# A change to a kernel

A Trainium2 kernel in Tile for eight cores. Each change is traced through the code before it is run; then its result is given, and at the end why.

## The inputs

From the reference program:

~~~python
kernel_name = 'mk_recurrent_d1_jaxref_r2_4894c2'
_drawn_inputs = setup_float32
def setup_float32(seed: int=0):
    np.random.seed(seed)
    _w = jnp.asarray
    def _L0_attn_setup():
        import jax, jax.numpy as jnp
        import numpy as np
        LN_EPS = 1e-05
        key = jax.random.key(0)
        ks = jax.random.split(key, 5)
        B, S, E, H = (4, 512, 512, 16)
        sd = E ** (-0.5)
        return {'x': jax.random.normal(ks[0], (B, S, E), jnp.float32), 'Wq': jax.random.normal(ks[1], (E, E), jnp.float32) * sd, 'Wk': jax.random.normal(ks[2], (E, E), jnp.float32) * sd, 'Wv': jax.random.normal(ks[3], (E, E), jnp.float32) * sd, 'bias_table': jax.random.normal(ks[4], (2 * S - 1, H), jnp.float32) * 0.02, 'ln_gamma': jnp.ones((E,), jnp.float32), 'ln_beta': jnp.zeros((E,), jnp.float32)}
    _L0_attn_in = _L0_attn_setup()
    def _L0_ffn_setup():
        import jax, jax.numpy as jnp
        import numpy as np
        import math
        BETA = 0.9
        THRESHOLD = 1.0
        NUM_STEPS = 5
        ALPHA = 2.0
        @jax.custom_vjp
        def spike_fn(u):
            return (u > 0).astype(u.dtype)
        def _spike_fwd(u):
            return (spike_fn(u), u)
        def _spike_bwd(u, g):
            s = jnp.pi / 2.0 * ALPHA * u
            return (g * (ALPHA / 2.0) / (1.0 + s * s),)
        spike_fn.defvjp(_spike_fwd, _spike_bwd)
        key = jax.random.key(0)
        k1, k2, k3 = jax.random.split(key, 3)
        n_embd = 512
        x = jax.random.normal(k1, (4, 1024, n_embd), dtype=jnp.float32)
        W_fc = jax.random.normal(k2, (4 * n_embd, n_embd), dtype=jnp.float32) / math.sqrt(n_embd)
        W_proj = jax.random.normal(k3, (n_embd, 4 * n_embd), dtype=jnp.float32) / math.sqrt(4 * n_embd)
        return {'x': x, 'W_fc': W_fc, 'W_proj': W_proj}
    _L0_ffn_in = _L0_ffn_setup()
    _d = {'L0_attn_x': _L0_attn_in['x'], 'L0_attn_Wq': _L0_attn_in['Wq'], 'L0_attn_Wk': _L0_attn_in['Wk'], 'L0_attn_Wv': _L0_attn_in['Wv'], 'L0_attn_bias_table': _L0_attn_in['bias_table'], 'L0_attn_ln_gamma': _L0_attn_in['ln_gamma'], 'L0_attn_ln_beta': _L0_attn_in['ln_beta'], 'L0_ffn_W_fc': _L0_ffn_in['W_fc'], 'L0_ffn_W_proj': _L0_ffn_in['W_proj']}
    _x0 = _d['L0_attn_x']
    _d['L0_attn_x'] = jax.random.normal(jax.random.fold_in(jax.random.key(0), 1), (8, 1024, 512), dtype=_x0.dtype)
    del _x0
    return _d
def setup_float32(seed=0):
    import zlib
    import numpy as np
    out = dict(_drawn_inputs(seed))
    spreads = {'L0_attn_ln_gamma': (1.0, 0.2), 'L0_attn_ln_beta': (0.0, 0.1)}
    factors = {'L0_attn_Wq': 6.036, 'L0_attn_Wk': 5.863}
    for name, (base, spread) in spreads.items():
        noise = np.random.default_rng([zlib.crc32(name.encode()), seed]).standard_normal(out[name].shape)
        drawn = base * np.exp(spread * noise) if base else spread * noise
        out[name] = jnp.asarray(drawn.astype(out[name].dtype))
    for name, factor in factors.items():
        out[name] = (out[name] * factor).astype(out[name].dtype)
    return out
def setup_inputs():
    return {k: jnp.asarray(v).astype(jnp.bfloat16) for k, v in setup_float32(0).items()}
~~~

## The kernel

This version passes the check below.

~~~python
import contextlib
from collections import deque
import numpy as np
import concourse.bass as bass
import concourse.tile as tile
from concourse import mybir
from concourse.masks import make_identity
BF = mybir.dt.bfloat16
F32 = mybir.dt.float32
I32 = mybir.dt.int32
U16 = mybir.dt.uint16
AF = mybir.ActivationFunctionType
ALU = mybir.AluOpType
PSUM = bass.MemoryType.PSUM
DRAM = bass.MemoryType.DRAM
S, E, H, D, F = 1024, 512, 16, 32, 2048
NB, EK, FT = 8, 4, 16
SCALE = E ** -0.5
LN_EPS = 1e-5
SHIFT = 4.0
SUM_LO, SUM_HI = 1e-30, 1e30
XW = 1152
TABW = 1280
ENGINES = [getattr(mybir.EngineType, e) for e in ("PE", "DVE", "Activation", "Pool", "SP")]
MESH = ("core_a", "core_b", "hbm")
def input_shard_spec():
    return {
        "L0_attn_x": (MESH, None, None),
        "L0_attn_Wq": (("core_a", "core_b"), "hbm"),
        "L0_attn_Wk": (("core_a", "core_b"), "hbm"),
        "L0_attn_Wv": (("core_a", "core_b"), "hbm"),
        "L0_ffn_W_fc": (MESH, None),
        "L0_ffn_W_proj": (None, MESH),
    }
def _spike_count(y):
    mem = np.float32(0.0)
    count = 0
    for _ in range(5):
        reset = np.float32(1.0) if mem - np.float32(1.0) > 0 else np.float32(0.0)
        mem = np.float32(np.float32(np.float32(0.9) * mem) + y) - reset
        count += int(mem - np.float32(1.0) > 0)
    return count
def _bf16(v):
    bits = np.asarray([v], np.float32).view(np.uint32)
    return ((bits + 0x8000) & 0xFFFF0000).astype(np.uint32).view(np.float32)[0]
def _spike_thresholds():
    found = []
    for k in range(1, 6):
        lo, hi = np.float32(0.0), np.float32(2.0)
        while np.nextafter(lo, hi) < hi:
            mid = np.float32((lo + hi) / np.float32(2.0))
            if _spike_count(mid) >= k:
                hi = mid
            else:
                lo = mid
        found.append(float(lo))
    return found
def kernel(tc, ins, outs):
    nc = tc.nc
    out = outs[0]
    x_in = ins["L0_attn_x"]
    groups = [list(range(8))]
    thresholds = _spike_thresholds()
    rises = []
    levels = [(k / 5.0) / (1.0 + np.exp(-k / 5.0)) for k in range(1, 6)]
    for level in levels:
        rises.append(float(_bf16(level - sum(rises))))
    with contextlib.ExitStack() as stack:
        pool = lambda name, bufs, **kw: stack.enter_context(tc.tile_pool(name=name, bufs=bufs, **kw))
        const = pool("const", 1)
        small = pool("small", 8)
        work = pool("work", 2)
        ppool = pool("p", 26)
        xtoep = pool("xtoep", 2)
        gat = pool("gat", 2)
        dram = pool("dram", 1, space=DRAM)
        sc_pool = pool("sc", 3, space=PSUM)
        misc_pool = pool("misc", 2, space=PSUM)
        def misc(shape, dt=F32):
            return misc_pool.tile(shape, dt, name="misc", tag="misc")
        x_sb = const.tile([128, NB, E], BF, name="x_sb")
        wsh = ppool.tile([128, 3, 256], BF, name="wsh", tag="p")
        for i, nm in enumerate("kqv"):
            nc.scalar.dma_start(out=wsh[:, i, :], in_=ins["L0_attn_W" + nm][:, :])
        for t in range(0, NB, 2):
            nc.sync.dma_start(out=x_sb[:, t:t + 2, :], in_=x_in[0, t * 128:(t + 2) * 128, :].rearrange("(a p) c -> p a c", p=128))
        tab = work.tile([128, 8, H], BF, name="tab", tag="tab", bufs=1)
        rows = 2 * 512 - 1
        nc.sync.dma_start(out=tab[:, 0:7, :], in_=ins["L0_attn_bias_table"][0:896, :].rearrange("(a p) h -> p a h", p=128))
        nc.sync.dma_start(out=tab[0:127, 7, :], in_=ins["L0_attn_bias_table"][896:rows, :])
        fsh = ppool.tile([128, 2, 512], BF, name="fsh", tag="p")
        nc.sync.dma_start(out=fsh[:], in_=ins["L0_ffn_W_fc"][:, :].rearrange("(i p) c -> p i c", p=128))
        psh = ppool.tile([128, 4, 256], BF, name="psh", tag="p")
        nc.sync.dma_start(out=psh[:], in_=ins["L0_ffn_W_proj"][:, :].rearrange("(a p) c -> p a c", p=128))
        gamma = const.tile([128, E], BF, name="gamma")
        beta = const.tile([128, E], BF, name="beta")
        for t, nm in ((gamma, "gamma"), (beta, "beta")):
            nc.sync.dma_start(out=t[:], in_=ins["L0_attn_ln_" + nm][:].unsqueeze(0).broadcast_to([128, E]))
        head = tc.manual_schedule(engines={mybir.EngineType.PE, mybir.EngineType.DVE, mybir.EngineType.Activation})
        head.__enter__()
        ident = const.tile([128, 128], BF, name="ident")
        make_identity(nc, ident[:])
        nexpo = const.tile([128, 1], F32, name="nexpo")
        nc.gpsimd.memset(nexpo[:], -0.5)
        flip = const.tile([128, 128], BF, name="flip")
        negone = const.tile([128, 128], BF, name="negone")
        nc.vector.memset(negone[:], -1.0 / D)
        blk = const.tile([128, 128], BF, name="blk")
        nc.vector.memset(blk[:], 0.0)
        for j in range(4):
            nc.vector.memset(blk[32 * j:32 * j + 32, 32 * j:32 * j + 32], 1.0)
        onecol = const.tile([128, 1], BF, name="onecol")
        nc.vector.memset(onecol[:], 1.0)
        def gather(dst, src):
            with tc.collective(replica_groups=groups, shared_outs=[dst], sems=1) as cc:
                (recv,) = cc.sems
                inc = cc.remote_dma_broadcast_einops(dst, src, remote_sem=recv, repeat="R p f -> S p R f")
                cc.wait_inc(recv, inc, acquire=[dst])
        wq_all = gat.tile([128, 6144], BF, name="wq_all", tag="big")
        wmine = ppool.tile([128, 3, 2, 128], BF, name="wmine", tag="p")
        ps = misc([128, 3, 2, 128], BF)
        for i in range(3):
            for j in range(2):
                nc.tensor.transpose(ps[:, i, j, :], wsh[:, i, j * 128:(j + 1) * 128], ident[:])
            if i == 1:
                nc.scalar.copy(wmine[:, 0:2], ps[:, 0:2])
        nc.scalar.copy(wmine[:, 2], ps[:, 2])
        wkq = wq_all[:, 0:4096].rearrange("p (r f) -> p r f", r=8)
        wv = wq_all[:, 4096:6144].rearrange("p (r f) -> p r f", r=8)
        gather(wkq, wmine[:, 0:2].rearrange("p i j c -> p (i j c)"))
        gather(wv, wmine[:, 2].rearrange("p j c -> p (j c)"))
        kqview = wkq.rearrange("p (a b) (i j c) -> p a b i j c", b=2, i=2, j=2)
        vview = wv.rearrange("p (a b) (j c) -> p a b j c", b=2, j=2)
        def wqkv(nm, g, e):
            return kqview[:, g, e // 2, "kq".index(nm), e % 2, :]
        xnT = const.tile([128, EK, S], BF, name="xnT")
        o_bias = const.tile([128, NB, E], BF, name="o_bias")
        xnR = o_bias[:].rearrange("p (e a) c -> p e (a c)", e=EK)
        def moments(src):
            st = small.tile([128, 6], F32, name="st", tag="st")
            nc.vector.bn_stats(st[:], src)
            return st
        def aggregate(st):
            mv = small.tile([128, 2], F32, name="mv", tag="mv")
            nc.vector.bn_aggr(mv[:], st[:])
            return mv
        def inv_std(mv):
            rstd = small.tile([128, 1], F32, name="rstd", tag="rstd")
            nc.vector.tensor_scalar(rstd[:], mv[:, 1:2], LN_EPS, None, op0=ALU.add)
            nc.gpsimd.tensor_tensor(rstd[:], rstd[:], nexpo[:], op=ALU.pow)
            return rstd
        def norm_in(t, mv, rstd):
            xn = work.tile([128, E], BF, name="xn", tag="xn")
            nc.vector.tensor_scalar(xn[:], x_sb[:, t, :], mv[:, 0:1], rstd[:], op0=ALU.subtract, op1=ALU.mult)
            cols = slice(t * 128, t * 128 + 128)
            ps = sc_pool.tile([128, EK, 128], F32, name="xr", tag="sc")
            for e in range(EK):
                nc.tensor.matmul(ps[:, e, :], xn[:, e * 128:(e + 1) * 128], flip[:], start=e == 0, stop=e == EK - 1)
            nc.scalar.copy(xnR[:, :, cols], ps[:])
            ps = misc([128, EK, 128], BF)
            for e in range(EK):
                nc.tensor.transpose(ps[:, e, :], xn[:, e * 128:(e + 1) * 128], ident[:])
            nc.scalar.copy(xnT[:, :, cols], ps[:])
        st, mvs, rst = {}, {}, {}
        def feed(t):
            if t < NB:
                st[t] = moments(x_sb[:, t, :])
            if t == 0:
                nc.vector.tensor_copy(flip[:], ident[:, ::-1])
            if 0 <= t - 1 < NB:
                mvs[t - 1] = aggregate(st[t - 1])
            if t >= 2:
                norm_in(t - 2, mvs[t - 2], rst[t - 2])
            if 0 <= t - 1 < NB:
                rst[t - 1] = inv_std(mvs[t - 1])
        for t in range(NB):
            feed(t)
        kT = const.tile([128, 4, S], BF, name="kT")
        qT = const.tile([128, 4, S], BF, name="qT")
        kvar = const.tile([128, 4], F32, name="kvar")
        SH = {}
        def proj_k(g):
            ssb = small.tile([128, 2], BF, name="ssb", tag="ssb")
            ss = small.tile([128, 2], F32, name="ss", tag="ss")
            for c in range(2):
                yield 1.05
                ps = misc([128, 512])
                for e in range(EK):
                    nc.tensor.matmul(ps[:], wqkv("k", g, e), xnR[:, e, c * 512:(c + 1) * 512], start=e == 0, stop=e == EK - 1)
                kc = kT[:, g, c * 512:(c + 1) * 512]
                junk = work.tile([128, 512], BF, name="qsq", tag="qsq")
                if g == 0 and c == 1:
                    nc.scalar.activation(junk[:], ps[:], AF.Square, accum_out=ss[:, c:c + 1])
                    nc.vector.tensor_copy(kc, ps[:])
                else:
                    nc.vector.tensor_copy(kc, ps[:])
                    nc.vector.scalar_tensor_tensor(junk[:], kc, 1.0, kc, op0=ALU.mult, op1=ALU.mult, accum_out=ss[:, c:c + 1])
                nc.vector.tensor_copy(ssb[:, c:c + 1], ss[:, c:c + 1])
            yield 0.1
            ps = misc([128, 1])
            for c in range(2):
                nc.tensor.matmul(ps[:], blk[:], ssb[:, c:c + 1], start=c == 0, stop=c == 1)
            nc.vector.tensor_scalar(kvar[:, g:g + 1], ps[:], SHIFT * SHIFT / (D * S), None, op0=ALU.mult)
        def proj_q(g, hf):
            yield 0.0
            yield 1.05
            cols = slice(hf * 512, hf * 512 + 512)
            ps = misc([128, 512])
            for e in range(EK):
                nc.tensor.matmul(ps[:], wqkv("q", g, e), xnT[:, e, cols], start=e == 0, stop=e == EK - 1)
            qsq = work.tile([128, 512], BF, name="qsq", tag="qsq")
            nc.vector.tensor_copy(qT[:, g, cols], ps[:])
            nc.vector.tensor_tensor(qsq[:], qT[:, g, cols], qT[:, g, cols], op=ALU.mult)
            yield 0.27
            ps2 = misc([128, 512])
            nc.tensor.matmul(ps2[:], blk[:], qsq[:], start=True, stop=True)
            sh = work.tile([128, 512], U16, name="shift", tag="shift", bufs=5)
            SH[(g, hf)] = sh[:].bitcast(BF)
            msq = work.tile([128, 512], BF, name="msq", tag="msq", bufs=1)
            nc.vector.tensor_scalar(msq[:], ps2[:], kvar[:, g:g + 1], None, op0=ALU.mult)
            half = work.tile([128, 512], U16, name="half", tag="half", bufs=1)
            nc.vector.tensor_scalar(half[:], msq[:].bitcast(U16), 1, None, op0=ALU.logical_shift_right)
            nc.vector.tensor_scalar(sh[:], half[:], float(0x1FBD), None, op0=ALU.add)
        V1 = const.tile([128, NB, H, 34], BF, name="V1")
        nc.gpsimd.memset(V1[:, :, :, 32:33], 1.0)
        def proj_v(tb):
            yield 1.05
            ps = misc([128, 512])
            for e in range(EK):
                nc.tensor.matmul(ps[:].rearrange("p (a c) -> p a c", a=4), xnR[:, e, tb * 128:(tb + 1) * 128],
                                 vview[:, :, e // 2, e % 2, :], start=e == 0, stop=e == EK - 1)
            nc.vector.tensor_copy(V1[:, tb, :, 0:32], ps[:].rearrange("p (h d) -> p h d", d=32))
        VP = []
        def prefix_v():
            yield 0.0
            Vp = gat.tile([128, NB - 1, E], BF, name="Vp", tag="big")
            VP.append(Vp)
            acc = ppool.tile([128, E], F32, name="vacc", tag="p")
            for i in range(7):
                v = V1[:, i, :, 0:32]
                av = acc[:].rearrange("p (h d) -> p h d", d=32)
                if i == 0:
                    nc.gpsimd.tensor_copy(av, v)
                else:
                    nc.gpsimd.tensor_tensor(av, av, v, op=ALU.add)
                nc.gpsimd.tensor_copy(Vp[:, i, :], acc[:])
        tabd = dram.tile([H, TABW], BF, name="tabd")
        def table():
            yield 0.6
            ps = misc([128, 8, 128], BF)
            for a in range(8):
                n = 128 if a < 7 else 127
                nc.tensor.transpose(ps[0:H, a, 0:n], tab[0:n, a, :], ident[0:n, 0:n])
            tabT = work.tile([H, TABW], BF, name="tabT", tag="tabT", bufs=1)
            flat = ps[0:H].rearrange("p a c -> p (a c)")
            nc.vector.tensor_copy(tabT[:, 0:rows], flat[:, 0:rows])
            nc.vector.tensor_copy(tabT[:, rows:TABW], flat[:, rows - 1:rows].broadcast_to([H, TABW - rows]))
            nc.sync.dma_start(out=tabd[:], in_=tabT[:])
        wfcT = const.tile([128, 8, EK * 256], BF, name="wfcT")
        wpT = const.tile([128, 8, 2 * E], BF, name="wpT")
        def share_fc():
            yield 1.0
            mine = ppool.tile([128, EK, 2, 128], BF, name="fmine", tag="p")
            for i in range(2):
                ps = misc([128, EK, 128], BF)
                for e in range(EK):
                    nc.tensor.transpose(ps[:, e, :], fsh[:, i, e * 128:(e + 1) * 128], ident[:])
                nc.vector.tensor_copy(mine[:, :, i, :], ps[:])
            gather(wfcT[:], mine[:].rearrange("p e i c -> p (e i c)"))
        def share_proj():
            yield 1.0
            mine = ppool.tile([128, 2, 4, 128], BF, name="pmine", tag="p")
            for i in range(2):
                ps = misc([128, 4, 128], BF)
                for a in range(4):
                    nc.tensor.transpose(ps[:, a, :], psh[:, a, i * 128:(i + 1) * 128], ident[:])
                nc.vector.tensor_copy(mine[:, i, :, :], ps[:])
            gather(wpT[:], mine[:].rearrange("p i a c -> p (i a c)"))
        o_sb = const.tile([128, NB, E], BF, name="o_sb")
        started = set()
        CHUNKS = [(0, 4), (4, 2), (6, 1), (7, 1)]
        LAST = NB - 1
        def heads_of(t, pr, sb0, nsb, npr=1):
            return t[:, sb0:sb0 + nsb, pr * 64:(pr + npr) * 64]
        def bias_pair(pr):
            ps = None
            for jj in range(2):
                h = pr * 2 + jj
                xt = xtoep.tile([128, XW], BF, name="xt", tag="xt")
                src = bass.AP(tabd.tensor, tabd.offset + h * TABW, [[1, 128], [1, XW]])
                nc.sync.dma_start(out=xt[:], in_=src)
                yield 0.9
                if jj == 0:
                    ps = misc([128, NB, 2, 32])
                for dd in range(0, -8, -1):
                    nb = NB + dd
                    nc.tensor.matmul(ps[:, 0:nb, jj, :], xt[:, (dd + 7) * 128:(dd + 8) * 128], V1[:, -dd:NB, h, 0:32],
                                     start=dd == 0, stop=False)
                nc.tensor.matmul(ps[:, 1:NB, jj, :], xt[:, 1024:1152], VP[0][:, :, h * 32:h * 32 + 32], start=False, stop=True)
            nc.vector.tensor_copy(o_bias[:, :, pr * 64:pr * 64 + 64], ps[:].rearrange("p s j d -> p s (j d)"))
            started.add(pr)
            for c, (sb0, nsb) in enumerate(CHUNKS):
                if (pr, c) in started:
                    ov = heads_of(o_sb, pr, sb0, nsb)
                    nc.gpsimd.tensor_tensor(ov, ov, heads_of(o_bias, pr, sb0, nsb), op=ALU.add)
        P = {}
        def burst(c, g, b):
            sb0, nsb = CHUNKS[c]
            hf, w, n = sb0 // 4, nsb * 128, 4 // nsb
            off = sb0 * 128 - hf * 512
            pp = [ppool.tile([128, 2, 512], BF, name="p", tag="p") for _ in range(2)]
            sc = [sc_pool.tile([128, 2, 512], F32, name="sc", tag="sc") for _ in range(2)]
            for i in range(n):
                tb = b * n + i
                P[(c, g, tb)] = [(p, i * w) for p in pp]
                for j in range(4):
                    r = slice(32 * j, 32 * j + 32)
                    nc.tensor.matmul(sc[j // 2][:, j % 2, i * w:(i + 1) * w], kT[r, g, tb * 128:(tb + 1) * 128],
                                     qT[r, g, sb0 * 128:sb0 * 128 + w], start=i == 0, stop=False, tile_position=(32 * j, 0))
            for j in range(4):
                r = slice(32 * j, 32 * j + 32)
                nc.tensor.matmul(sc[j // 2][:, j % 2, :].rearrange("p (n w) -> p n w", n=n), negone[r, :],
                                 SH[(g, hf)][r, off:off + w].unsqueeze(1).broadcast_to([32, n, w]),
                                 start=False, stop=True, tile_position=(32 * j, 0))
            for i in range(2):
                nc.scalar.activation(pp[i][:], sc[i][:], AF.Exp, scale=SCALE)
        rsum = const.tile([128, H, NB], F32, name="rsum")
        def pv(c, g, part, parts, late=False):
            sb0, nsb = CHUNKS[c]
            nh = 4 // parts
            h0 = g * 4 + part * nh
            ps = None
            for jj in range(nh):
                if jj * nsb % 4 == 0:
                    yield 0.85
                if ps is None:
                    ps = misc([128, nh, nsb, 33])
                j = part * nh + jj
                for sb in range(nsb):
                    for tb in range(NB):
                        p, o = P[(c, g, tb)][j // 2]
                        nc.tensor.matmul(ps[:, jj, sb, :], p[:, j % 2, o + sb * 128:o + (sb + 1) * 128], V1[:, tb, g * 4 + j, 0:33],
                                         start=tb == 0, stop=tb == NB - 1)
            rs = rsum[:, h0:h0 + nh, sb0:sb0 + nsb]
            nc.vector.tensor_copy(rs, ps[:, :, :, 32])
            rcp = small.tile([128, nh, nsb], F32, name="rcp", tag="rcp")
            nc.vector.reciprocal(rcp[:], rs)
            rb = rcp[:].unsqueeze(3).broadcast_to([128, nh, nsb, 32])
            prs = list(range(h0 // 2, (h0 + nh) // 2))
            ov = heads_of(o_sb, prs[0], sb0, nsb, len(prs)).rearrange("p s (j d) -> p j s d", j=nh)
            if all(pr in started for pr in prs):
                bv = heads_of(o_bias, prs[0], sb0, nsb, len(prs)).rearrange("p s (j d) -> p j s d", j=nh)
                tmp = work.tile([128, nh, nsb, 32], F32, name="tmp", tag="tmp")
                nc.vector.tensor_tensor(tmp[:], ps[:, :, :, 0:32], rb, op=ALU.mult)
                (nc.vector if late else nc.gpsimd).tensor_tensor(ov, bv, tmp[:], op=ALU.add)
            else:
                assert not any(pr in started for pr in prs)
                nc.vector.tensor_tensor(ov, ps[:, :, :, 0:32], rb, op=ALU.mult)
            for pr in prs:
                started.add((pr, c))
            if sb0 == LAST:
                nc.vector.bn_stats(last_st[:, g, :], o_sb[:, LAST, g * 128:g * 128 + 128])
        last_st = const.tile([128, 4, 6], F32, name="last_st")
        hT = {}
        def fc(hf, ft):
            yield 1.05
            if ft % 2 == 0:
                hT[(hf, ft // 2)] = ppool.tile([128, 2, 512], BF, name="hT", tag="p")
            ps = misc([128, 512])
            for e in range(EK):
                nc.tensor.matmul(ps[:], wfcT[:, ft // 2, e * 256 + (ft % 2) * 128:e * 256 + (ft % 2) * 128 + 128],
                                 xnT[:, e, hf * 512:hf * 512 + 512], start=e == 0, stop=e == EK - 1)
            u = work.tile([128, 512], BF, name="u", tag="u")
            dst = hT[(hf, ft // 2)][:, ft % 2, :]
            if hf == 1 and ft % 2 == 0:
                nc.scalar.activation(u[:], ps[:], AF.Relu)
                nc.vector.tensor_tensor(dst, u[:], u[:], op=ALU.mult)
            else:
                nc.vector.tensor_scalar(u[:], ps[:], 0.0, None, op0=ALU.max)
                (nc.vector if hf else nc.gpsimd).tensor_tensor(dst, u[:], u[:], op=ALU.mult)
        G = {}
        def proj(hf, tt):
            ps = None
            for ft in range(FT):
                if ft % 4 == 0:
                    yield 1.05
                if ps is None:
                    ps = misc([128, 512])
                nc.tensor.matmul(ps[:], hT[(hf, ft // 2)][:, ft % 2, tt * 128:(tt + 1) * 128],
                                 wpT[:, ft // 2, (ft % 2) * E:(ft % 2 + 1) * E], start=ft == 0, stop=ft == FT - 1)
            y = ppool.tile([128, 512], F32, name="y", tag="p")
            nc.scalar.copy(y[:], ps[:])
            t = hf * 4 + tt
            if t == LAST - 1:
                passed = [ppool.tile([128, 2, 512], BF, name="passed", tag="p") for _ in range(3)]
                G[t] = [passed[k // 2][:, k % 2, :] for k in range(5)]
                for k in range(5):
                    nc.vector.tensor_scalar(G[t][k], y[:], thresholds[k], rises[k], op0=ALU.is_gt, op1=ALU.mult)
            else:
                gt = work.tile([128, E], BF, name="g", tag="g", bufs=4)
                spikes(y[:], gt[:], 512)
                G[t] = gt
                waiting.append(t)
                finish_waiting()
        def add_steps(m, n):
            ps = sc_pool.tile([128, n], F32, name="sc", tag="sc")
            for k in range(5):
                nc.tensor.matmul(ps[:], ident[:], m[k], start=k == 0, stop=k == 4)
            return ps
        def finished(sb):
            gt = G.pop(sb)
            mv = aggregate(moments(o_sb[:, sb, :]))
            rstd = inv_std(mv)
            z = work.tile([128, E], BF, name="z", tag="z")
            fin = gat.tile([128, E], BF, name="fin", tag="fin")
            nc.vector.tensor_scalar(z[:], o_sb[:, sb, :], mv[:, 0:1], rstd[:], op0=ALU.subtract, op1=ALU.mult)
            nc.vector.tensor_tensor(z[:], z[:], gamma[:], op=ALU.mult)
            nc.vector.tensor_tensor(z[:], z[:], beta[:], op=ALU.add)
            nc.vector.tensor_tensor(z[:], z[:], gt[:], op=ALU.mult)
            nc.vector.tensor_tensor(fin[:], z[:], x_sb[:, sb, :], op=ALU.add)
            return fin
        def landing():
            return (spare.pop() if spare else big_tile())[:, 0:8 * E].rearrange("p (r c) -> p r c", r=8)
        def store(sb, every):
            nc.sync.dma_start(out=out[:, sb * 128:(sb + 1) * 128, :].rearrange("r p e -> p r e"), in_=every)
        def finish(sb):
            fin = finished(sb)
            every = landing()
            gather(every, fin[:])
            store(sb, every)
        def spikes(y, gt, n):
            nc.vector.tensor_scalar(gt, y, thresholds[0], float(levels[0]), op0=ALU.is_gt, op1=ALU.mult)
            for k in range(1, 5):
                lv = work.tile([128, 512], BF, name="lv", tag="lv")
                nc.vector.tensor_scalar(lv[:, 0:n], y, thresholds[k], float(levels[k]), op0=ALU.is_gt, op1=ALU.mult)
                nc.vector.tensor_tensor(gt, gt, lv[:, 0:n], op=ALU.max)
        def last_norm(mv, rstd, z):
            nc.vector.tensor_scalar(z[:], o_sb[:, LAST, :], mv[:, 0:1], rstd[:], op0=ALU.subtract, op1=ALU.mult)
            nc.vector.tensor_tensor(z[:], z[:], gamma[:], op=ALU.mult)
            nc.vector.tensor_tensor(z[:], z[:], beta[:], op=ALU.add)
        def last_tiles(prev, c):
            hf, tt = divmod(LAST, 4)
            G[LAST - 1] = add_steps(G[LAST - 1], E)
            fin_a = finished(LAST - 1)
            free = wfcT[:].rearrange("p a b -> p (a b)")
            every_a = free[:, 0:8 * E].rearrange("p (r c) -> p r c", r=8)
            every_b = free[:, 8 * E:16 * E].rearrange("p (i r c) -> p i r c", i=2, r=8)
            big = big_tile()
            fin = gat.tile([128, E], BF, name="fin", tag="fin")
            z = work.tile([128, E], BF, name="z", tag="z")
            y = ppool.tile([128, 512], F32, name="y", tag="p")
            cols = [slice(i * 256, i * 256 + 256) for i in range(2)]
            g = {}
            def merge(i):
                t = work.tile([128, 512], BF, name="lv", tag="lv")
                nc.vector.tensor_tensor(t[:, 0:256], z[:, cols[i]], g[i], op=ALU.mult)
                nc.vector.tensor_tensor(fin[:, cols[i]], t[:, 0:256], x_sb[:, LAST, cols[i]], op=ALU.add)
            def proj_half(i):
                ps = misc([128, 256])
                for ft in range(FT):
                    a = (ft % 2) * E + i * 256
                    nc.tensor.matmul(ps[:], hT[(hf, ft // 2)][:, ft % 2, tt * 128:(tt + 1) * 128],
                                     wpT[:, ft // 2, a:a + 256], start=ft == 0, stop=ft == FT - 1)
                nc.scalar.copy(y[:, cols[i]], ps[:])
            def steps(i):
                m = ppool.tile([128, 5, 256], BF, name="steps", tag="steps", bufs=2)
                for k in range(5):
                    nc.vector.tensor_scalar(m[:, k, :], y[:, cols[i]], thresholds[k], rises[k], op0=ALU.is_gt, op1=ALU.mult)
                return [m[:, k, :] for k in range(5)]
            with tc.collective(replica_groups=groups, shared_outs=[every_a, every_b], sems=3) as cc:
                def send(k, dst, src):
                    return cc.remote_dma_broadcast_einops(dst, src, remote_sem=cc.sems[k], repeat="R p f -> S p R f")
                inc = send(2, every_a, fin_a[:])
                run(pv(*prev, 0, 1, late=True))
                low = check_sums(c)
                proj_half(0)
                proj_half(1)
                count = count_rows(low)
                cc.wait_inc(cc.sems[2], inc, acquire=[every_a])
                store(LAST - 1, every_a)
                mv = aggregate(last_st)
                rstd = inv_std(mv)
                m = steps(0)
                g[0] = add_steps(m, 256)[:]
                last_norm(mv, rstd, z)
                flag = make_flag(count)
                bad = load_flag(flag, c)
                with tc.If(bad > 0, preferred_fallthrough_block=True, label=f"sums{c}"):
                    true_max_attention(c, big)
                    mv = aggregate(moments(o_sb[:, LAST, :]))
                    last_norm(mv, inv_std(mv), z)
                m = steps(1)
                g[1] = add_steps(m, 256)[:]
                incs = []
                for i in range(2):
                    merge(i)
                    incs.append(send(i, every_b[:, i], fin[:, cols[i]]))
                for i in range(2):
                    cc.wait_inc(cc.sems[i], incs[i], acquire=[every_b[:, i]])
            for i in range(2):
                nc.sync.dma_start(out=out[:, LAST * 128:(LAST + 1) * 128, cols[i]].rearrange("r p e -> p r e"), in_=every_b[:, i])
        def check_sums(c):
            sb0, nsb = CHUNKS[c]
            ok = work.tile([128, H, nsb], F32, name="ok", tag="ok", bufs=1)
            rs = rsum[:, :, sb0:sb0 + nsb]
            nc.vector.tensor_scalar(ok[:], rs, SUM_LO, None, op0=ALU.is_ge)
            nc.vector.scalar_tensor_tensor(ok[:], rs, SUM_HI, ok[:], op0=ALU.is_le, op1=ALU.mult)
            low = small.tile([128, 1], BF, name="low", tag="low", bufs=1)
            nc.vector.tensor_reduce(low[:], ok[:], axis=mybir.AxisListType.XY, op=ALU.min)
            return low
        def read_check(low):
            return make_flag(count_rows(low))
        def count_rows(low):
            ps = misc([1, 1])
            nc.tensor.matmul(ps[:], low[:], onecol[:], start=True, stop=True)
            return ps
        def make_flag(ps):
            flag = small.tile([1, 1], I32, name="flag", tag="flag", bufs=2)
            nc.vector.tensor_scalar(flag[:], ps[:], 127.5, None, op0=ALU.is_lt)
            return flag
        def load_flag(flag, c):
            bad = nc.values_load(flag[0:1, 0:1], min_val=0, max_val=1)
            tc.mark_branch_hint_location(f"sums{c}", bad, engines=ENGINES)
            return bad
        spare = []
        def big_tile():
            return gat.tile([128, 6144], BF, name="big", tag="big")
        def fall_back(bad, c):
            big = big_tile()
            spare.append(big)
            with tc.If(bad > 0, preferred_fallthrough_block=True, label=f"sums{c}"):
                true_max_attention(c, big)
            checked.add(c)
            finish_waiting()
        def true_max_attention(c, slow):
            with tc.For_i(CHUNKS[c][0], sum(CHUNKS[c]), 1) as sb:
                with tc.For_i(0, 4, 1) as g:
                    qs, ks = slow[:, 0:128], slow[:, 128:1152]
                    p, pT = (slow[:, a:a + 1024].rearrange("p (a c) -> p a c", a=2) for a in (1152, 2176))
                    vs = slow[:, 3200:3200 + NB * 4 * 34].rearrange("p (t h d) -> p t h d", t=NB, h=4)
                    on = slow[:, 4288:4416]
                    sc = sc_pool.tile([128, 2, 512], F32, name="sc", tag="sc")
                    aux = sc_pool.tile([128, 1024], F32, name="aux", tag="sc")
                    ps_slow = aux[:, 0:256].bitcast(BF).rearrange("p (i c) -> p i c", i=4)
                    acc = aux[:, 512:545]
                    nc.vector.tensor_copy(qs, qT[:, bass.ds(g, 1), bass.ds(sb * 128, 128)].rearrange("p g c -> p (g c)"))
                    nc.vector.tensor_copy(ks, kT[:, bass.ds(g, 1), :].rearrange("p g c -> p (g c)"))
                    nc.vector.tensor_copy(vs[:, :, :, 0:33], V1[:, :, bass.ds(g * 4, 4), 0:33])
                    for j in range(4):
                        r = slice(32 * j, 32 * j + 32)
                        for i in range(2):
                            nc.tensor.matmul(sc[:, i, :], qs[r, :], ks[r, i * 512:(i + 1) * 512],
                                             start=True, stop=True, tile_position=(32 * j, 0))
                        mx = small.tile([128, 1], F32, name="mx", tag="mx", bufs=1)
                        nc.vector.tensor_reduce(mx[:], sc[:].rearrange("p a c -> p (a c)"), axis=mybir.AxisListType.X, op=ALU.max)
                        nc.vector.tensor_scalar(mx[:], mx[:], -SCALE, None, op0=ALU.mult)
                        nc.scalar.activation(p, sc[:], AF.Exp, scale=SCALE, bias=mx[:])
                        for i in range(2):
                            for k in range(4):
                                nc.tensor.transpose(ps_slow[:, k, :], p[:, i, k * 128:(k + 1) * 128], ident[:])
                            nc.vector.tensor_copy(pT[:, i, :], ps_slow.rearrange("p i c -> p (i c)"))
                        for tb in range(NB):
                            nc.tensor.matmul(acc, pT[:, tb // 4, (tb % 4) * 128:(tb % 4 + 1) * 128], vs[:, tb, j, 0:33],
                                             start=tb == 0, stop=tb == NB - 1)
                        rc = small.tile([128, 1], F32, name="rc", tag="rc", bufs=1)
                        nc.vector.reciprocal(rc[:], acc[:, 32:33])
                        nc.vector.tensor_scalar(on[:, 32 * j:32 * j + 32], acc[:, 0:32], rc[:], None, op0=ALU.mult)
                    sl = (slice(None), bass.ds(sb, 1), bass.ds(g * 128, 128))
                    nc.vector.tensor_tensor(o_sb[sl].rearrange("p s d -> p (s d)"), on, o_bias[sl].rearrange("p s d -> p (s d)"), op=ALU.add)
        def run(gen):
            for _ in gen:
                pass
        waiting = []
        checked = set()
        def chunk_of(sb):
            return next(c for c, (a, n) in enumerate(CHUNKS) if a <= sb < a + n)
        def finish_waiting():
            while waiting and chunk_of(waiting[0]) in checked:
                finish(waiting.pop(0))
        class Filler:
            def __init__(self):
                self.items = deque()
                self.cost = None
                self.gen = None
            def add(self, gen, front=False):
                (self.items.appendleft if front else self.items.append)(gen)
            def spend(self, credit):
                while True:
                    if self.gen is None:
                        if not self.items:
                            return 0.0
                        self.gen = self.items.popleft()
                        self.cost = next(self.gen, None)
                    if self.cost is not None and credit < self.cost * 0.6:
                        return credit
                    if self.cost is not None:
                        credit -= self.cost
                        self.cost = next(self.gen, None)
                    if self.cost is None:
                        self.gen = None
        def weave(*gens):
            live = list(gens)
            pending = [next(g, None) for g in live]
            while any(p is not None for p in pending):
                for i, g in enumerate(live):
                    if pending[i] is not None:
                        yield pending[i]
                        pending[i] = next(g, None)
        def seq(*gens):
            for g in gens:
                yield from g
        def step(gen, n=1):
            for _ in range(n):
                next(gen, None)
        head.__exit__(None, None, None)
        order = tc.manual_schedule(engines={mybir.EngineType.PE})
        order.__enter__()
        k0, q0 = proj_k(0), proj_q(0, 0)
        step(k0)
        step(q0, 2)
        step(k0)
        feed(NB)
        step(q0)
        feed(NB + 1)
        step(k0)
        run(k0)
        run(q0)
        run(proj_v(0))
        run(proj_v(1))
        fill = Filler()
        fill.add(share_fc())
        fill.add(share_proj())
        fill.add(weave(proj_k(1), proj_q(1, 0), seq(*[proj_v(tb) for tb in range(2, 5)])))
        fill.add(weave(proj_k(2), proj_q(2, 0), seq(*[proj_v(tb) for tb in range(5, 8)])))
        fill.add(prefix_v())
        fill.add(table())
        fill.add(weave(proj_k(3), proj_q(3, 0), seq(fc(0, 0), fc(0, 1), fc(0, 2))))
        for g in range(4):
            fill.add(weave(proj_q(g, 1), seq(fc(0, 3 + 3 * g), fc(0, 4 + 3 * g))))
            fill.add(bias_pair(2 * g))
            fill.add(fc(0, 5 + 3 * g))
            fill.add(bias_pair(2 * g + 1))
        fill.add(fc(0, 15))
        for tt in range(4):
            fill.add(proj(0, tt))
        for ft in range(FT):
            fill.add(fc(1, ft))
        for tt in range(3):
            fill.add(proj(1, tt))
        credit = 0.0
        prev = None
        pending = None
        for c, (sb0, nsb) in enumerate(CHUNKS):
            for g in range(4):
                attn = iter(())
                for b in range(2 * nsb):
                    burst(c, g, b)
                    if b == 0 and prev is not None:
                        parts = max(1, CHUNKS[prev[0]][1] // 2)
                        attn = seq(*[pv(*prev, i, parts, prev[0] == 3) for i in range(parts)])
                    credit += 2.05
                    for _ in range(2 if b == 0 else 1):
                        cost = next(attn, None)
                        credit -= cost or 0.0
                    slot = 2 * nsb * g + b
                    if pending is not None:
                        if slot == 1:
                            if nsb < 4:
                                run(attn)
                            low = check_sums(pending)
                        if slot == 3:
                            flag = read_check(low)
                        if slot == 5:
                            assert all(pr in started for pr in range(8))
                            fall_back(load_flag(flag, pending), pending)
                            pending = None
                    credit = fill.spend(credit)
                run(attn)
                prev = (c, g)
            pending = c
        fill.spend(1e9)
        order.__exit__(None, None, None)
        tail = tc.manual_schedule(engines={mybir.EngineType.PE, mybir.EngineType.DVE, mybir.EngineType.Pool, mybir.EngineType.Activation})
        tail.__enter__()
        last_tiles(prev, pending)
        tail.__exit__(None, None, None)
~~~

## The check

Each version is built for the chip and then run in the instruction-level simulator with its race detector on. The run must end, and the outputs must be finite and agree with the reference within bounds. A version can fail by a data race, a semaphore race, a deadlock, NaN or inf, wrong values, a read of memory that it has not written, or a refusal by the build. The simulator fills memory that was never written with NaN and refuses most reads of bytes that still belong to an earlier tile. Tile gives a tile its slot at its first write; tiles of one tag take their slots in the order in which the code first writes them, while other ready work may be reordered; a deadlock over slots is found when the kernel is built.

## Change 1, to the kernel above

~~~diff
--- before.py
+++ after.py
@@ -402,20 +402,24 @@
                 G[t] = gt
                 waiting.append(t)
                 finish_waiting()
-        def add_steps(m, n):
-            ps = sc_pool.tile([128, n], F32, name="sc", tag="sc")
+        def add_steps(m, n, ps=None):
+            ps = ps or sc_pool.tile([128, n], F32, name="sc", tag="sc")
             for k in range(5):
                 nc.tensor.matmul(ps[:], ident[:], m[k], start=k == 0, stop=k == 4)
             return ps
-        def finished(sb):
-            gt = G.pop(sb)
+        Z = {}
+        def normed(sb):
             mv = aggregate(moments(o_sb[:, sb, :]))
             rstd = inv_std(mv)
-            z = work.tile([128, E], BF, name="z", tag="z")
-            fin = gat.tile([128, E], BF, name="fin", tag="fin")
+            z = ppool.tile([128, E], BF, name="z", tag="p") if sb == LAST - 1 else work.tile([128, E], BF, name="z", tag="z")
             nc.vector.tensor_scalar(z[:], o_sb[:, sb, :], mv[:, 0:1], rstd[:], op0=ALU.subtract, op1=ALU.mult)
             nc.vector.tensor_tensor(z[:], z[:], gamma[:], op=ALU.mult)
             nc.vector.tensor_tensor(z[:], z[:], beta[:], op=ALU.add)
+            return z
+        def finished(sb):
+            gt = G.pop(sb)
+            z = Z.pop(sb, None) or normed(sb)
+            fin = gat.tile([128, E], BF, name="fin", tag="fin")
             nc.vector.tensor_tensor(z[:], z[:], gt[:], op=ALU.mult)
             nc.vector.tensor_tensor(fin[:], z[:], x_sb[:, sb, :], op=ALU.add)
             return fin
@@ -484,17 +488,18 @@
                 g[0] = add_steps(m, 256)[:]
                 last_norm(mv, rstd, z)
                 flag = make_flag(count)
+                merge(0)
+                m = steps(1)
+                g[1] = add_steps(m, 256, misc([128, 256]))[:]
                 bad = load_flag(flag, c)
                 with tc.If(bad > 0, preferred_fallthrough_block=True, label=f"sums{c}"):
                     true_max_attention(c, big)
                     mv = aggregate(moments(o_sb[:, LAST, :]))
                     last_norm(mv, inv_std(mv), z)
-                m = steps(1)
-                g[1] = add_steps(m, 256)[:]
-                incs = []
-                for i in range(2):
-                    merge(i)
-                    incs.append(send(i, every_b[:, i], fin[:, cols[i]]))
+                    merge(0)
+                incs = [send(0, every_b[:, 0], fin[:, cols[0]])]
+                merge(1)
+                incs.append(send(1, every_b[:, 1], fin[:, cols[1]]))
                 for i in range(2):
                     cc.wait_inc(cc.sems[i], incs[i], acquire=[every_b[:, i]])
             for i in range(2):
@@ -531,6 +536,8 @@
             with tc.If(bad > 0, preferred_fallthrough_block=True, label=f"sums{c}"):
                 true_max_attention(c, big)
             checked.add(c)
+            if c == chunk_of(LAST - 1):
+                Z[LAST - 1] = normed(LAST - 1)
             finish_waiting()
         def true_max_attention(c, slow):
             with tc.For_i(CHUNKS[c][0], sum(CHUNKS[c]), 1) as sb:
~~~

### Trace

1. The hunks, in order.
- `add_steps` takes an optional `ps`. With none it still takes a two-bank `sc` slot.
- `finished` is split. `normed(sb)` does the moments, rstd, z, gamma and beta. For sb 6 the tile `z` moves from `work` tag "z" to `ppool` tag "p", and dictionary `Z` carries it.
- `last_tiles`: `merge(0)`, `steps(1)` and the `g[1]` sum move ahead of `load_flag` and the `tc.If`. `g[1]` now lives in a `misc` bank.
- `merge(0)` is repeated inside the If. The sends keep indices 0 and 1 and semaphores `cc.sems[0]` and `cc.sems[1]`.
- `fall_back`: after the If for chunk_of(6) = 2, `Z[6] = normed(6)`.

2. Is `Z[6]` set before `finished(6)`, and from final data? CHUNKS is (0,4),(4,2),(6,1),(7,1), so chunk 2 is pending while c = 3. There nsb = 1 and slot = 2g + b. Slot 1 is g=0, b=1, where `run(attn)` finishes pv(2,3) before `check_sums(2)`. Slot 3 is g=1, b=1. Slot 5 is g=2, b=1, where `fall_back(..., 2)` runs. By then every pv(2, g) has been written, and `assert all(pr in started ...)` shows that every bias pair has been traced. If a pv came before its bias, `bias_pair` adds it into `o_sb`; if after, pv adds it. Either add precedes slot 5 in the code. The If may rewrite `o_sb[:, 6, :]`, and `normed(6)` follows it, so Tile's tracking orders that read. Block 6 has no later writer: chunk 3 touches only block 7, and its loop is `For_i(7, 8, 1)`. The early normalisation reads final values.

3. Can `finished(6)` come through another path and miss Z? `proj(1,2)` gives t = 6 = LAST-1, which goes to `passed`, never to `waiting`. Only `last_tiles` calls `finished(LAST - 1)`, after `G[6]` has become a PSUM tile. `Z.pop(sb, None)` returns the tile there. For sb 0 to 5 it returns None and `normed` takes its old `work` path. The `or` tests need a tile object to be true; no printed line gives a tile another truth value.

4. Does the long-lived `z` in tag "p" (26 slots) starve a slot? Its size is 512 x 2 = 1024 bytes, under the tag's 2048-byte tiles, so SBUF does not grow.
- At slot 5 the hf=0 hT tiles are dead if any fc(1, ft) has been traced, because fill places proj(0, 0..3) before fc(1, 0). That leaves at most 8 hT tiles.
- The burst tiles are 4 for (3,2), plus up to 4 for (3,1) whose readers are finishing. Later come 4 for (3,3).
- `passed` takes 3, `y` about 2, and z 1.
- The sum is 8 + 8 + 3 + 2 + 1 = 22, below 26.

5. Could z's first write form a cycle with later "p" tiles, which must be first written after it? Its inputs are `o_sb`, the chunk 2 If, and `inv_std` on DVE and Pool, all earlier in the code. Any slot it waits for belongs to an older tile whose readers also come earlier, since step 4 leaves spare slots over the tiles with readers still to come. Every edge points backwards in the code, so there is no cycle.

6. PSUM in the tail. `sc` has 3 slots of two banks and `misc` 2 of one, making all 8 banks. `G[6]` takes an sc slot, released by the `z * gt` multiply in `finished`. `g[0]` takes one and is held through the If, because the inner `merge(0)` reads it. `true_max_attention` takes `sc` and `aux`: 1 + 2 = 3, which fits. Had `g[1]` taken an sc slot before the If, the total would be 4; it comes from `misc` instead.

7. Does the `misc` bank for `g[1]` become free? The sequence is pv(3,3), proj_half(0), proj_half(1), count, g[1]. Each earlier tile has a reader above: the pv reads on DVE, the two `nc.scalar.copy(y...)`, and `make_flag(count)`. With two slots, g[1] needs the release of proj_half(1) or count, both with readers ahead in the held engine orders. No `misc` tile is taken inside the If, and g[1] keeps its slot until `merge(1)`.

8. Do the held DVE and PE orders cross? DVE: steps(0), last_norm, make_flag, merge(0), steps(1). PE: count, g[0] sum, g[1] sum. merge(0) waits for g[0], which needs steps(0); the g[1] sum waits for steps(1), after merge(0). Each wait points to something already issued. `steps` has bufs=2 and exactly two tiles.

9. Is `merge(0)` right on both branches? Not taken: z comes from `last_norm(mv, rstd, z)`, g[0] is complete, and `fin[:, 0:256]` is final. Taken: z is rewritten, then the repeated merge rewrites the same columns from new z and the untouched g[0]. g depends only on y, never on `o_sb`. `merge(1)` comes after the If and reads whichever z is current. Values agree either way.

10. Could the rewrite of `fin` race a send? `incs = [send(0, ...)]` is after the If, so no transfer reads `fin` while merge(0) can run. `merge(1)` writes columns 256:512 while send 0 reads 0:256, which are disjoint. The waits pair `cc.sems[i]` with `incs[i]` as before, and semaphore 2 has already been waited for; no semaphore gains a second increment.

11. `fin` now takes its slot before the If. Tag "fin" has two: one goes to `fin_a`, the other belonged to an earlier `finish` whose gather ended in its own collective. The send of `fin_a` only reads its slot. The extra "lv" tile inside the If finds two slots whose earlier users are all earlier DVE work; merge(1) follows on the same engine.

12. Legality: each merge multiply has one PSUM input, g, and one SBUF input, z, within the Trainium skill's limit of one PSUM tensor input per VectorE instruction. The g[1] sum is 256 fp32 = 1024 bytes, inside one bank, with start on k = 0. PE writes g[1] in a different bank from g[0], so it does not collide with merge(0)'s read under the skill's bank rule.

13. Weighing: no race, missing writer, extra semaphore increment or slot cycle was found. The riskiest new access is the pre-If `merge(0)` with its conditional redo; it closes because `send(0, ...)` stands after the If. Next is z held in tag "p", closed by the count of 22 against 26. The forecast is a pass, with residual doubt over the builder's treatment of g[0], whose last read is inside the If.

Verdict before the run: it passes the check (chance of passing: 87 in 100).

### Result

The version passed the check.

## Why change 1 passed

A near version deadlocked:

~~~text
concourse.bass_interp.DeadlockException: Deadlock detected!
Tile sc_4481 (needed by I-4456, BassTileConditionalBlock from kernel.py::495) is waiting for a slot of tag 'sc' (without tag= or offset=, a tile's tag is its name) of pool 'sc' (bufs=3); only 2 of that tag's slots are held (by sc_4411, sc_4431), but this control-flow block can't start until as many are free as its body uses.
If the tiles on a line above must be live at the same time, raise bufs= for their tag or give some of them another tag.
[cut]
~~~

From that version to this one:

~~~diff
--- before.py
+++ after.py
@@ -403,6 +403,6 @@
                 waiting.append(t)
                 finish_waiting()
-        def add_steps(m, n):
-            ps = sc_pool.tile([128, n], F32, name="sc", tag="sc")
+        def add_steps(m, n, ps=None):
+            ps = ps or sc_pool.tile([128, n], F32, name="sc", tag="sc")
             for k in range(5):
                 nc.tensor.matmul(ps[:], ident[:], m[k], start=k == 0, stop=k == 4)
@@ -491,5 +491,5 @@
                 merge(0)
                 m = steps(1)
-                g[1] = add_steps(m, 256)[:]
+                g[1] = add_steps(m, 256, misc([128, 256]))[:]
                 bad = load_flag(flag, c)
                 with tc.If(bad > 0, preferred_fallthrough_block=True, label=f"sums{c}"):
~~~

The place most likely to break is the `tc.If` in `last_tiles`. Its body, `true_max_attention`, takes `sc` and `aux`, two slots of tag "sc", and the near version's message says such a block "can't start until as many are free as its body uses". With `bufs=3`, one slot at most may stay held across it.

`g[0]` is held there because `merge(0)` reads it again inside the If. In the near version `g[1]` came from `add_steps(m, 256)` before the If and was read by `merge(1)` after it, so it held a second slot. The message lists two holders, `sc_4411` and `sc_4431`; these are likely the `g[0]` and `g[1]` tiles. One slot was free where two were needed, and the second holder could be released only after the If.

The passing line is `g[1] = add_steps(m, 256, misc([128, 256]))[:]`. It puts the sum in tag "misc", which the If body never uses. The "sc" count is then 1 + 2 = 3. The rule comes from the message; the counts come from the code.

Repeating `merge(0)` is sound because `send(0, ...)` still follows the If, as it did before the change, so `fin[:, 0:256]` is final before it is sent.

On a chip. No chip run of this version is shown, and a pass in the simulator leaves that open.

The trace in hindsight. The forecast was right, and step 6 decided it: "1 + 2 = 3, which fits", with 4 for `g[1]` in "sc". The near run confirms that count.

Step 5 holds only through its own clause "since step 4 leaves spare slots over the tiles with readers still to come": any hT tile live at slot 5 is read later, by `proj` or `proj_half`, so z must find its slot among the others. The 22 there is a loose estimate from assumed filler progress, not a trace of `Filler.spend`.

Step 3 rests on unseen tile truth value. The pass settles that the build accepts it, and step 13's doubt over `g[0]`, read last inside the If.

Step 10 is wrong that "semaphore 2 has already been waited for": `cc.wait_inc` here only declares the count and holds no engine, and the `store` that reads `every_a` waits for it. Its conclusion stands because each of the three semaphores carries one send.

To carry over. When work moves ahead of a Tile `If`, count for each tag the tiles live across the block plus all slots its body takes against `bufs`, even if the arm rarely runs.
